# A change to a kernel

A Trainium2 kernel in raw Bass. Each change is traced through the code before it is run; then its result is given, and at the end why.

## The kernel

This version passes the check below. Parts that the changes do not touch are left out, as marked.

~~~python
from contextlib import ExitStack
import concourse.bass as bass
from concourse import mybir
P = 128
B, S, D = 2, 1024, 256
T = B * S // P
TB = T // B
KD = D // P
NK = 77
H = 16
DK = 64
HD = D // H
PAIRS = H // 2
PW = 2 * NK
# ... lines 15 to 28 left out
G4 = 512
NG = B * S // G4
NE = 8
# ... lines 32 to 65 left out
    last = min(c * P + P, HK) - 1
    return c * P // NK, last // NK - c * P // NK + 1
class Chain:
# ... lines 69 to 79 left out
    def enter(self, turn, each):
        self.at = self.n + (self.base if isinstance(self.base, int) else 0)
        self.base, self.n, self.each = self.at + turn * each, 0, each
    def leave(self, turns):
        assert self.n == self.each, (self.n, self.each)
        self.base, self.n = self.at + turns * self.each, 0
# ... lines 86 to 92 left out
def build(nc, x, ctxT, maskT, mask1, consts, small, wk0, wv0, wq0T, wo0, bo0, cw1, cw2, cw3, cw4,
          gw1, gw2, gw3, wq1, wk1, wv1, wo1, wr, w1, w3, w2, ws1, ws3, ws2, out, dbg=None):
    st = ExitStack()
    with st:
        def sb(name, cols, dt=F32, rows=P):
            return st.enter_context(nc.sbuf_tensor(name, [rows] + (cols if isinstance(cols, list) else [cols]), dt))
        def sem(name):
            return st.enter_context(nc.semaphore(name))
        ps = st.enter_context(nc.psum_tensor("ps", [P, 8, 512], F32))
        xs = sb("x_rows", [T, D])
        con = sb("consts_sb", C_N)
        par = sb("params_sb", V_N)
        ctx = sb("ctx_sb", [KD, B * NK])
        early = sb("early", 2 * NE * KD * F)
        middle = sb("middle", NE * FC * D + T * RW)
        work = sb("work", 7392)
        late = sb("late", 7168)
        mrow_u8 = sb("mask_row_u8", [B, NK], mybir.dt.uint8, 1)
        mrf = sb("mask_row_f", [B, NK], rows=1); mval = sb("mask_valid", [4], rows=1)
        masks = sb("masks", 4 * HK // 2 + B * S // 2 + B * S // 4)
        stats = sb("stats", [T, 6]); mv = sb("mean_var", [T, 2])
        vare = sb("var_eps", T); rstd = sb("rstd", T); mhalf = sb("minus_half", T)
        mx = sb("maxes", H); den = sb("den", H); rden = sb("rden", H)
        gate = sb("gates", 4); gw = sb("gate_work", 8)
        ones_bf = sb("ones_bf", P, BF16)
        up_bf = sb("upper_bf", P, BF16)
        gcx = sb("gc_x", [KD, B]); gh1 = sb("gc_h1", B); gh2 = sb("gc_h2", B, rows=64); gtan = sb("gc_tanh", B)
        cpl = sb("coupling", 4); hb = sb("half_biases", 2)
        def cut(region, at, shape):
            n = 1
            for s in shape:
                n *= s
            v = region[:, at:at + n]
            if len(shape) == 1:
                return v
            names = "abcd"[:len(shape)]
            return v.rearrange(f"p ({' '.join(names)}) -> p {' '.join(names)}", **dict(zip(names[1:], shape[1:])))
# ... lines 130 to 134 left out
        warm = cut(work, 0, [2 * P])
# ... lines 136 to 147 left out
        st_x = cut(early, 0, [KD, NG, G4])
        xng = cut(early, 4096, [NG, 4, D])
        h1 = [cut(early, 8192 + 1024 * p, [2, G4]) for p in range(2)]
        h2 = [cut(early, 10240 + 512 * p, [G4]) for p in range(2)]
        h3 = [cut(early, 11264 + 512 * p, [G4]) for p in range(2)]
        tt = [cut(early, 12288 + 512 * p, [G4]) for p in range(2)]
        cs = cut(early, 13312, [G4]); u0 = cut(early, 13824, [G4]); u1 = cut(early, 14336, [G4])
# ... lines 155 to 157 left out
        xn = [cut(work, 256 * p, [D]) for p in range(2)]
        xnT = [cut(work, 512 + 256 * p, [KD, P]) for p in range(2)]
        qT = [cut(work, 1024 + 256 * p, [KD, P]) for p in range(2)]
        xa = cut(work, 512, [2 * KD, P])
        sc = [cut(work, 1536 + HK * p, [HK]) for p in range(2)]
        pt = [cut(work, 4000 + KC * P * p, [KC, P]) for p in range(2)]
        att = cut(work, 6560, [D])
# ... lines 165 to 173 left out
        csum = cut(late, B * 2 * PW, [KD, NG])
# ... lines 175 to 178 left out
        odd = cut(late, B * 2 * PW + KD * NG, [2])
        nets = lw + 2048
        fw1 = cut(late, nets, [KD, 256]); fw2 = cut(late, nets + 512, [KD, P]); fw3 = cut(late, nets + 768, [64])
        fw4 = late[:, nets + 832:nets + 960]
        cb3 = late[:, nets + 1408:nets + 1410]
        gwt1 = cut(late, nets + 960, [KD, P]); gwt2 = cut(late, nets + 1216, [64])
        gwt3 = late[0:64, nets + 1280:nets + 1408]
        sw13 = cut(late, 0, [2, KD, F]); sw2 = cut(late, 2048, [FC, D]); xTs = cut(late, 3072, [NG, KD, G4])
        xT = [xTs[:, (o + 2) % NG, :, :] for o in range(NG)]
        sil_s = [cut(work, 3600 + 512 * p, [G4]) for p in range(4)]
        hs = [cut(work, 512, [FC, G4]), cut(masks, 1600, [FC, G4])]
        xg2 = [cut(work, 2560 + RW * p, [RW]) for p in range(4)]
        xgT2 = [cut(work, 5648 + 512 * p, [2, KD, P]) for p in range(2)]
        xg = xg2[2:4]
        xgT = [xgT2[1][:, p, :, :] for p in range(2)]
        wb = [cut(late, 3072 * p, [2, KD, F]) for p in range(2)]
        sil2 = [cut(work, 3600 + 256 * f, [2 * P]) for f in range(FC)]
        hT2 = [cut(work, 4624 * p, [FC, 2 * P]) for p in range(2)]
        sil = [cut(work, 3600 + 512 * p, [F]) for p in range(2)]
        hh = [cut(work, 4624 + 512 * p, [F]) for p in range(2)]
# ... lines 199 to 205 stand in the diff
        cmpq = cut(masks, 1280, [NE, 2]); cnt = cut(masks, 1312, [2, NE]); under = cut(masks, 1328, [2, NE, NE])
        first = cut(masks, 1456, [2, NE]); thr = cut(masks, 1472, [2, NE])
        rem, lim, far = [cut(masks, 1488 + NE * n, [NE]) for n in range(3)]
        scn = cut(masks, 1512, [2, SLOTS]); full_n = cut(masks, 1592, [1])
        scmp = cut(masks, 0, [2, SLOTS, NE]); sdif = cut(masks, 2 * SLOTS * NE, [SLOTS])
        oh = [oh0, oh1]
        m1 = sb("top1", T); m2 = sb("top2", T); r1 = sb("route_r", T)
        esum = sb("route_sum", T); ersum = sb("route_rsum", T)
        wt = [sb(f"route_w{k}", T) for k in range(2)]
        msk = sb("route_mask", [T, NE], BF16)
        sexp = sb("slot_expert_1", SLOTS)
        sei = sb("slot_expert", SLOTS, I32)
        idx = [sb(f"row_index{k}", T, U32) for k in range(2)]
        spare = work[:, 7392 - RW:7392]
        slot_meta = sb("slot_tokens", [SLOTS, 2])
        turn = sb("turn", 1)
        to = [sb(f"out_index{k}", 1, U32) for k in range(2)]
        rows_in = nc.dram_tensor("expert_rows", (SLOTS * P, RW), F32, kind="Internal").ap()
        names = """ld_x0 ld_x ld_par ld_con vo_fill ld_ctx ld_k0 ld_k1 ld_q ld_q2 ld_v0 ld_v1 ld_o ld_mask ld_bo warm_done ld_ffn ld_l1 ld_w13 ld_w2 ld_sh ld_sh2
        dve_seq act_seq pool_seq var_done rstd_done memset_done gate_done
        su_mm su_kv su_wsum su_shift su_w su_w2 su_pa su_pb su_ea su_ed su_turn su_ta su_td bo_done ones_done su1_mm su1_dve va_fill ld_va mask_done mrow_done
# ... lines 227 to 233 stand in the diff
            return i + k // 2 + (k % 2) * TB
        def ffn_group(n):
            return n // 2 % 2 + 2 * (n % 2)
        block = st.enter_context(nc.Block())
        @block.sync
        def _(sp):
            sp.dma_start(ctx[:], ctxT).then_inc(q["ld_ctx"], 16)
            def weights(dst, src, n, name):
                a, z = 4 * P * n, 4 * P * n + 4 * P
                sp.dma_start(dst[:, :, a:z], src[:, a:z].rearrange("(k p) n -> p k n", p=P)).then_inc(q[name], 16)
            def tiles(a, z, name):
                for b in range(B):
                    t = TB * b
                    sp.dma_start(xs[:, t + a:t + z, :],
                                 x[P * (t + a):P * (t + z), :].rearrange("(t p) d -> p t d", p=P)).then_inc(q[name], 16)
            wq_rows = wq0T.rearrange("(j p) n -> p j n", p=P)
            weights(wk_s, wk0, 0, "ld_k0")
            weights(wk_s, wk0, 1, "ld_k1")
            sp.dma_start(wq_s[:, 0:4, :], wq_rows[:, 0:4, :]).then_inc(q["ld_q"], 16)
            weights(wv_s, wv0, 0, "ld_v0")
            tiles(0, 2, "ld_x0")
# ... lines 255 to 261 stand in the diff
            for dst, src in ((wv1s, wv1), (wo1s, wo1)):
                sp.dma_start(dst, src.rearrange("(k p) n -> p k n", p=P)).then_inc(q["ld_l1"], 16)
            for dst, src in ((wk1s, wk1), (wq1s, wq1)):
                for k in range(KD):
                    for m in range(2):
                        sp.dma_start(dst[:, k, P * m:P * m + P].rearrange("p (r e) -> p r e", r=4),
                                     src[P * k:P * k + P, :].rearrange("p (r m e) -> p r m e", r=4, m=2)[:, :, m, :]
                                     ).then_inc(q["ld_l1"], 16)
            for dst, src in ((fw1[:], cw1.rearrange("(k p) n -> p k n", p=P)),
# ... lines 271 to 277 stand in the diff
                sp.dma_start(rows_in[s * P:(s + 1) * P, :], spare).then_inc(q["r_zero"], 16)
            sp.dma_start(out[T * P:(T + 1) * P, :], spare[:, 0:D]).then_inc(q["st_out"], 16)
            sp.wait_ge(q["n_pv"], T)
            for e in range(NE):
                sp.dma_start(w2s[:, e, :, :], w2[e].rearrange("(f p) d -> p f d", p=P)).then_inc(q["ld_w2"], 16)
            sp.wait_ge(q["su1_dve"], 2)
            for h in range(H):
                for c in range(NK * h // P, (NK * h + NK - 1) // P + 1):
                    a, z = max(NK * h, P * c), min(NK * h + NK, P * c + P)
                    sp.dma_start(va[a - P * c:z - P * c, :, c, h - heads_of(c)[0], 0:HD],
                                 vtok[a - NK * h:z - NK * h, :, HD * h:HD * h + HD]).then_inc(q["ld_va"], 16)
            sp.wait_ge(q["f_bt"], T // 2)
            sp.wait_ge(q["ld_va"], 16 * (H + KC - 1))
            for e in range(NE):
                sp.dma_start(w13[:, e, 0, :, :], w1[e].rearrange("(k p) n -> p k n", p=P)).then_inc(q["ld_w13"], 16)
                sp.dma_start(w13[:, e, 1, :, :], w3[e].rearrange("(k p) n -> p k n", p=P)).then_inc(q["ld_w13"], 16)
            sp.wait_ge(q["a_sc"], 4 * T)
            sp.dma_start(sw13[:, 0, :, :], ws1.rearrange("(k p) n -> p k n", p=P)).then_inc(q["ld_sh"], 16)
            sp.dma_start(sw13[:, 1, :, :], ws3.rearrange("(k p) n -> p k n", p=P)).then_inc(q["ld_sh"], 16)
            sp.wait_ge(q["a_pv"], T)
            sp.dma_start(sw2, ws2.rearrange("(f p) d -> p f d", p=P)).then_inc(q["ld_sh2"], 16)
# ... lines 299 to 303 left out
            for o in range(NG - 2):
                store(o)
            sp.wait_ge(q["r_scat0"], T * 16)
            sp.wait_ge(q["r_scat1"], T * 16)
# ... lines 308 to 322 left out
            def load_weights(i, k):
                j = 2 * i + k
                e = sp.value_load(sei[0:1, bass.ds(2 * j, 1)], min_val=0, max_val=NE - 1)
                for w, src in enumerate((w1, w3)):
                    sp.dma_start(wb[k][:, w, :, :], src[bass.ds(e, 1), :, :].rearrange("a (k p) n -> p (a k) n", p=P)
# ... lines 328 to 331 left out
            sp.wait_ge(q["s_h"], 2 * FC * NG)
            load_weights(0, 0)
            load_weights(0, 1)
            store(NG - 2)
            store(NG - 1)
# ... lines 337 to 350 left out
        def _(pool):
# ... lines 352 to 388 left out
            pool.wait_ge(q["r_zero"], 16 * SLOTS)
            pool.wait_ge(q["r_row"], 1)
            for k in range(2):
                pool.wait_ge(q["r_pos"], k + 1)
# ... lines 393 to 405 left out
            pool.wait_ge(q["st_out"], 16 * (NG + 1))
# ... lines 407 to 414 left out
        def _(pe):
            def mm(o, l, r, start=True, stop=True, **kw):
                return nc.tensor.matmul(o, l, r, start=start, stop=stop, **kw)
            def tr(o, i, rows=P):
                return nc.tensor.transpose(o, i, ident[0:rows, 0:rows])
            pe.wait_ge(q["warm_done"], 1)
            for n in range(4):
                mm(ps[:, 7, 0:2 * P], warm[:, 0:P], warm)
            def project(w, n):
                for j in range(4 * n, 4 * n + 4):
                    u = j // 3
                    o = ps[:, 3 * w + u, PW * (j - 3 * u):PW * (j - 3 * u) + PW]
                    for k in range(KD):
                        last = mm(o, (wk_s, wv_s)[w][:, k, P * j:P * j + P], ctx[:, k, :], k == 0, k == KD - 1)
# ... lines 429 to 439 left out
            for t in range(T):
                last = mm(ps[:, (6, 7, 0)[t // 6], NK * (t % 6):NK * (t % 6) + NK],
# ... lines 442 to 446 left out
            def unit(n):
# ... lines 448 to 452 left out
                for j in range(j0, j1):
                    for r in range(2):
                        rows = slice(64 * r, 64 * r + 64)
                        last = mm(ps[:, UNIT_BANKS[n][r], PW * (j - j0):PW * (j - j0) + PW],
# ... lines 457 to 476 left out
            def turn_out(g):
# ... lines 478 to 485 left out
                for c in (c0, c0 + 1):
                    w = min(P, HK - P * c)
                    for m in range(KD):
                        last = tr(turned(g)[0:w, c - c0, P * m:P * m + P], voT[:, b, m, P * c:P * c + w])
                last.then_inc(q["su_turn"], 1)
            def su1(w):
                pe.wait_ge(q["ld_l1"], 160)
                pe.wait_ge(q["f_a4"], 2 * w + 3)
                if w == 0:
                    for m in range(2):
                        for k in range(KD):
                            last = mm(ps[:, 7, PW * m:PW * m + PW], wk1s[:, k, P * m:P * m + P], ctx[:, k, :],
                                      k == 0, k == KD - 1)
                else:
                    for b in range(B):
                        for k in range(KD):
                            last = mm(ps[0:NK, 7, D * b:D * b + D], ctx[:, k, NK * b:NK * b + NK], wv1s[:, k, :],
                                      k == 0, k == KD - 1)
                last.then_inc(q["su1_mm"], 1)
            def xt0(i, k):
# ... lines 506 to 508 left out
                for m in range(KD):
                    last = tr(ps[:, 5, P * m:P * m + P], xn[k % 2][:, P * m:P * m + P])
                last.then_inc(q["n_tx"], 1)
            def trans_p(i, k, pre, ready, groups=(0, 1, 2)):
# ... lines 513 to 515 left out
                for j in groups:
                    c0, c1 = PTG[j]
                    after(pe, q[pre + "_pt"], 3 * t + j - 1)
                    for c in range(c0, c1):
                        w = min(P, HK - P * c)
                        last = tr(ps[0:w, first + (k + j) % 2, P * (c - c0):P * (c - c0) + P],
                                  sc[k % 2][:, P * c:P * c + w])
                    last.then_inc(q[pre + "_tp"], 1)
            def scores0(i, k, seeded=True):
# ... lines 525 to 527 left out
                for u, (a, z) in enumerate(UNITS):
# ... lines 529 to 531 left out
                    else:
                        mm(ps[:, u, 0:n], mlhs[:, p, 0:P], spread(id_bf, 1, [NK, z - a, NK]), True, True)
                    for m in range(KD):
                        last = mm(ps[:, u, 0:n], xnT[p][:, m, :], gk[:, p, m, NK * a:NK * z], False, m == KD - 1,
                                  skip_group_check=True)
                    last.then_inc(q["n_sc"], 1)
            def pv0(i, k, groups=(0, 1, 2)):
# ... lines 539 to 542 left out
                for j in groups:
                    pe.wait_ge(q["n_pt"], 3 * t + j + 1)
                    for c in range(*PTG[j]):
                        last = mm(ps[:, 6 + p, 0:D], pt[p][:, c, :], vo[:, p, c, :], c == 0, c == KC - 1)
# ... lines 547 to 582 left out
            def to_columns(n, banks):
                g = ffn_group(n)
                pe.wait_ge(q["f_xn"], 4 * n + 4)
                for m in range(KD):
                    for j in range(4):
                        last = tr(ps[:, banks[m], P * j:P * j + P], xng[:, g, j, P * m:P * m + P])
                    last.then_inc(q["f_tx"], 1)
            def net1(n, o):
                g = ffn_group(n)
                pe.wait_ge(q["f_upd"], n + 1)
                for m in range(KD):
                    last = mm(ps[:, 4 * (n % 2) + o, :], fw1[:, m, P * o:P * o + P], st_x[:, m, g, :],
                              m == 0, m == KD - 1)
                last.then_inc(q["f_l1"], 1)
            def net2(n):
                pe.wait_ge(q["f_a1"], 2 * n + 2)
                for m in range(KD):
                    last = mm(ps[:, 4 * (n % 2) + 2, :], fw2[:, m, :], h1[n % 2][:, m, :], m == 0, m == KD - 1)
                last.then_inc(q["f_l2"], 1)
            def net3(p):
                pe.wait_ge(q["f_a2"], 2 * p + 2)
                after(pe, q["f_a4"], 2 * p)
                mm(ps[0:64, 3, :], fw3[:], h2[0])
                mm(ps[64:P, 3, :], fw3[:], h2[1]).then_inc(q["f_l3"], 1)
            def net4(p):
# ... lines 608 to 610 left out
                for k in range(2):
                    rows = slice(64 * k, 64 * k + 64)
                    mm(ps[:, 7 - 4 * k, :], fw4[rows], h3[p % 2][rows, :]).then_inc(q["f_l4"], 1)
            def to_rows(n, u, bank):
                g = ffn_group(n)
                pe.wait_ge(q["f_upd"], 2 * NG + n + 5)
                for j in range(2):
                    for m in range(KD):
                        at = P * (2 * u + j)
                        last = tr(ps[:, bank, D * j + P * m:D * j + P * m + P], st_x[:, m, g, at:at + P])
# ... lines 621 to 640 left out
            def pooled(l, r, o, n):
                pe.wait_ge(q["f_gact"] if n else q["f_gcx"], n if n else 1)
                for m in range(len(l)):
                    last = mm(o, l[m], r[m], m == 0, m == len(l) - 1)
# ... lines 645 to 673 left out
            def keep_warm(n, bank):
                for _ in range(n):
                    mm(ps[:, bank, :], fw1[:, 0, 0:P], fw1[:].rearrange("p k n -> p (k n)"))
            keep_warm(2, 1)
            def columns1(i, k, x=True, a=True):
# ... lines 679 to 682 left out
                if x:
                    pe.wait_ge(q["a_xn"], n + 1)
                    for m in range(KD):
                        last = tr(ps[:, 7, P * m:P * m + P], xn[k % 2][:, P * m:P * m + P])
                if a:
                    pe.wait_ge(q["a_att"], n - 2)
                    for m in range(KD):
                        last = tr(ps[:, 7, D + P * m:D + P * m + P], att[:, P * m:P * m + P])
                last.then_inc(q["a_tx"], 1)
            def queries(i, k, x=True, a=True):
                n = 2 * i + k
                pe.wait_ge(q["a_xt"], n + 1)
                if x:
                    for o in range(2):
                        for m in range(KD):
                            last = mm(ps[:, 7, P * o:P * o + P], wq1s[:, m, P * o:P * o + P], xa[:, m, :],
                                      m == 0, m == KD - 1)
                if a:
                    for m in range(KD):
                        last = mm(ps[:, 7, D:2 * D], xa[:, KD + m, :], wo1s[:, m, :], m == 0, m == KD - 1)
                last.then_inc(q["a_qm"], 1)
            def scores1(i, k, seeded=True):
# ... lines 705 to 707 left out
                for m in range(2):
                    for r in range(4):
# ... lines 710 to 712 left out
                        last = mm(ps[:, r, PW * m:PW * m + PW], qT[p][rows, m, :], kb1[rows, p, m, :],
# ... lines 714 to 716 left out
            def pv1(i, k):
# ... lines 718 to 720 left out
                for c in range(KC):
# ... lines 722 to 724 left out
                    last = mm(ps[:, 6, 17 * h0:17 * (h0 + n)], pt[p][:, c, :], va[:, p, c, 0:n, :],
# ... lines 726 to 740 left out
            for b in range(B):
                last = mm(ps[:, 4, NK * b:NK * b + NK], ones_bf[0:1, :], mrow[b])
# ... lines 743 to 746 left out
            for r in range(4):
                last = mm(ps[:, r, 0:4 * NK], ones_bf[0:1, :], spread(mrow[0], 1, [1, 4, NK]))
# ... lines 749 to 769 left out
                columns1(0, n + 1)
                if n > 2:
                    pe.wait_ge(q["f_res"], n + 2)
                trans_p(0, n - 1, "a", "_exp", (0, 1))
                queries(0, n + 1)
                trans_p(0, n - 1, "a", "_exp", (2,))
                pe.wait_ge(q["a_pt"], 3 * (n - 1) + 2)
                to_rows(n // 2 + 1, n % 2, 4 + n % 2)
                pv1(0, n - 1)
            pe.wait_ge(q["f_res"], 8)
            with pe.Fori(3, TB - 1) as i:
                step1(i, 0)
                step1(i, 1)
            step1(TB - 1, 0)
            step1(TB - 1, 1, nxt=False)
            def router_xt(o, bank):
                pe.wait_ge(q["r_xn"], 4 * o + 4)
                for m in range(KD):
# ... lines 788 to 801 stand in the diff
            pv1(TB - 1, 1)
            pe.wait_ge(q["a_sub"], 4 * T)
            router_xt(0, 0)
            pe.wait_ge(q["a_pt"], 3 * T)
# ... lines 806 to 813 stand in the diff
                for w in range(2):
                    for m in range(KD):
                        last = mm(ps[:, 2 * (n % 3) + w, :], sw13[:, w, m, P * f:P * f + P],
                                  xT[o][:, m, :], m == 0, m == KD - 1)
                    last.then_inc(q["s_h"], 1)
            def s_down(o, u):
                pe.wait_ge(q["s_hs"], 4 * o + 4)
                after(pe, q["s_res"], 2 * o + u - 1)
                for j in range(2):
                    for f in range(FC):
                        at = P * (2 * u + j)
                        last = mm(ps[:, 6 + u, D * j:D * j + D], hs[o % 2][:, f, at:at + P], sw2[:, f, :],
# ... lines 826 to 843 stand in the diff
            for t in range(1, T + 1):
# ... lines 845 to 857 stand in the diff
            s_down(1, 1)
            s_up(2, 2)
            s_up(2, 3)
            s_up(3, 0)
            s_down(2, 0)
            for f in range(1, FC):
                s_up(3, f)
            s_down(2, 1)
            def expert_of(s):
                return pe.value_load(sei[0:1, bass.ds(s, 1)], min_val=0, max_val=NE - 1)
            def d_trans(i, k):
                j = 2 * i + k
                pe.wait_ge(q[f"d_ld{k % 2}"], 32 * (i + k // 2 + 1))
                after(pe, q["d_xt"], j)
                for u in range(2):
                    for m in range(KD):
                        at = D * u + P * m
                        last = tr(ps[:, 4, at:at + P], xg2[2 * (k % 2) + u][:, P * m:P * m + P])
                last.then_inc(q["d_tx"], 1)
            def d_up(i, k, lagging=None):
# ... lines 878 to 880 left out
                for f in range(FC):
                    after(pe, q["d_hh"], 4 * j - 3 + f)
                    for w in range(2):
                        for m in range(KD):
                            last = mm(ps[:, f, 2 * P * w:2 * P * w + 2 * P],
# ... lines 886 to 891 left out
            def d_down(i, k, e=None):
# ... lines 893 to 897 left out
                for u in range(2):
                    for f in range(FC):
                        last = mm(ps[:, 7 - u, 0:D], hT2[k % 2][:, f, P * u:P * u + P],
# ... lines 901 to 907 left out
            def e_trans(i, k):
# ... lines 909 to 913 left out
                for m in range(KD):
                    last = tr(ps[:, 4, P * m:P * m + P], xg[k % 2][:, P * m:P * m + P])
                last.then_inc(q["e_tx"], 1)
            def e_up(i, k, lagging=None):
# ... lines 918 to 925 left out
                for w in range(2):
                    for m in range(KD):
                        last = mm(ps[:, 2 * p + w, :], xgT[p][:, m, :],
# ... lines 929 to 933 left out
            def e_hidden_t(i, k):
# ... lines 935 to 940 left out
                for u in range(2):
                    for f in range(2):
                        last = tr(ps[:, 5 + u, P * f:P * f + P], hh[k % 2][:, P * (2 * u + f):P * (2 * u + f) + P])
                    last.then_inc(q["e_th"], 1)
            def e_down(i, k, e=None):
# ... lines 946 to 951 left out
                for f in range(FC):
                    last = mm(ps[:, 7, 0:D], hT[k % 2][:, f, :],
# ... lines 954 to 961 left out
            pe.wait_ge(q["s_hs"], 4 * NG - 1)
            d_trans(0, 0)
            s_down(NG - 1, 0)
            s_down(NG - 1, 1)
# ... lines 966 to 992 left out
        def _(act):
            def copy(o, i):
                return nc.scalar.activation(o, i, ACT.Copy)
# ... lines 996 to 1007 left out
            for n in range(3):
                act.wait_ge(q["n_seed_mm"], n + 1)
                t0, t1 = 6 * n, min(6 * n + 6, T)
                copy(seed0[:, t0:t1, :].rearrange("p t k -> p (t k)"),
# ... lines 1012 to 1014 left out
            def even_rows(n):
                act.wait_ge(q["su_pa"], n + 1)
                copy(heads_rows(n, 0), unit_bank(n, 0)).then_inc(q["su_ea"], 1)
# ... lines 1018 to 1035 left out
            def ev_pt(i, k, pre, groups=(0, 1, 2)):
                t = 2 * i + k
                after(act, q[pre + "_pv"], t - 1)
                for j in groups:
                    c0, c1 = PTG[j]
                    act.wait_ge(q[pre + "_tp"], 3 * t + j + 1)
                    bank = ps[:, (3 if pre == "n" else 4) + (k + j) % 2, :]
                    if c1 < KC:
                        last = copy(pt[k % 2][:, c0:c1, :].rearrange("p c t -> p (c t)"), bank[:, 0:P * (c1 - c0)])
                    else:
                        copy(pt[k % 2][:, c0, :], bank[:, 0:P])
                        last = copy(pt[k % 2][0:LASTK, c0 + 1, :], bank[0:LASTK, P:2 * P])
# ... lines 1048 to 1053 left out
            def seeds0(i, k, units):
                t = 2 * i + k
                if units[0] == 0:
                    act.wait_ge(q["n_seeds"], 3)
                    copy(pick[:, k % 2, :], seed0[:, bass.ds(tile_of(i, k), 1), :].rearrange("p a n -> p (a n)")
                         ).then_inc(q["n_pick"], 1)
                    act.wait_ge(q["n_pick"], t)
                for u in units:
                    a, z = UNITS[u]
                    act.wait_ge(q["n_sub"], 3 * t - 2 + u)
                    copy(ps[:, u, 0:NK * (z - a)].rearrange("p (h t) -> p h t", t=NK),
# ... lines 1065 to 1171 left out
            def ev_columns(i, k, x=True, a=True):
# ... lines 1173 to 1176 left out
                copy(xa[:, c0:c1, :].rearrange("p k t -> p (k t)"), ps[:, 7, P * c0:P * c1]).then_inc(q["a_xt"], 1)
            def ev_q(i, k):
# ... lines 1179 to 1181 left out
                copy(qT[k % 2].rearrange("p k t -> p (k t)"), ps[:, 7, 0:D]).then_inc(q["a_q"], 1)
            def seeds(i, k, bands):
                t = 2 * i + k
                for u in bands:
                    a, z = BANDS[u]
                    act.wait_ge(q["a_sub"], 4 * t - 3 + u)
                    copy(ps[:, u, 0:NK * (z - a)].rearrange("p (h t) -> p h t", t=NK),
# ... lines 1189 to 1207 left out
            copy(seed.rearrange("p b t -> p (b t)"), ps[:, 4, 0:B * NK]).then_inc(q["seed_row"], 1)
# ... lines 1209 to 1216 left out
                step1(i, 0)
                step1(i, 1)
            step1(TB - 1, 0)
            step1(TB - 1, 1, nxt=False)
            ev_columns(TB - 1, 3, x=False)
            ev_pt(TB - 1, 1, "a")
            def ev_router(o, bank):
                for m in range(KD):
                    act.wait_ge(q["r_tx"], 2 * o + m + 1)
                    copy(xT[o][:, m, :], ps[:, bank + m, :]).then_inc(q["r_ev"], 1)
            ev_router(0, 0)
            ev_columns(TB - 1, 4, x=False)
            ev_router(1, 2)
            def s_silu(o, f):
                n = 4 * o + f
                act.wait_ge(q["s_h"], 2 * n + 1)
                after(act, q["s_hs"], n - 3)
                nc.scalar.activation(sil_s[n % 4], ps[:, 2 * (n % 3), :], ACT.Silu).then_inc(q["s_sil"], 1)
# ... lines 1235 to 1246 stand in the diff
                j = 2 * i + k
                act.wait_ge(q["d_tx"], j + 1)
                after(act, q["d_h"], 4 * j - 4)
                copy(xgT2[k % 2].rearrange("p u k t -> p (u k t)"), ps[:, 4, :]).then_inc(q["d_xt"], 1)
            def d_silu(i, k):
                j = 2 * i + k
                for f in range(FC):
                    act.wait_ge(q["d_h"], 4 * j + f + 1)
                    after(act, q["d_hh"], 4 * j - 3 + f)
                    nc.scalar.activation(sil2[f], ps[:, f, 0:2 * P], ACT.Silu).then_inc(q["d_sil"], 1)
            def e_xt(i, k):
                s = 2 * i + k
                act.wait_ge(q["e_tx"], s + 1)
                if isinstance(s, int) and s < 2:
                    act.wait_ge(q["d_h"], 4 * DOUBLES - 4)
                else:
                    act.wait_ge(q["e_h"], 2 * (s - 1))
                copy(xgT[k % 2].rearrange("p k t -> p (k t)"), ps[:, 4, 0:D]).then_inc(q["e_xt"], 1)
            def e_ht(i, k):
# ... lines 1266 to 1270 left out
                copy(hT[k % 2][:, 0:2, :].rearrange("p f t -> p (f t)"), ps[:, 5, 0:2 * P]).then_inc(q["e_hTa"], 1)
# ... lines 1272 to 1307 left out
        @block.vector
        def _(dve):
            v = nc.vector
            seq = Chain(dve, q["dve_seq"])
            def norm_stats(tile):
                seq.mark(v.bn_stats(stats[:, tile, :], xs[:, tile, :]))
            def norm(o, tile):
                return v.tensor_scalar(o, xs[:, tile, :], mv[:, tile, 0:1], rstd[:, tile:tile + 1]
                                       if isinstance(tile, int) else rstd[:, bass.ds(tile, 1)],
                                       ALU.subtract, ALU.mult)
            def variances(n):
                a, z = NORMS[n]
                seq.sync()
                for b in range(B):
                    for t in range(TB * b + 2 * a, TB * b + 2 * z):
                        seq.mark(v.bn_aggr(mv[:, t, :], stats[:, t, :]))
                seq.sync()
                v.tensor_scalar(quarters(vare[:])[:, :, a:z, :], quarters(mv[:, :, 1])[:, :, a:z, :], EPS, None,
# ... lines 1326 to 1331 stand in the diff
            for p in range(2):
                seq.mark(v.memset(pt[p][:, KC - 1, :], 0.0))
            seq.sync()
            for p in range(2):
                seq.mark(v.memset(pt[p][BO_ROW:BO_ROW + 1, KC - 1, :], 1.0))
            dve.wait_ge(q["ld_par"], 16)
            seq.mark(v.tensor_scalar(hb[:, 0:1], par[:, V_GB3:V_GB3 + 1], 0.5, None, ALU.mult))
            seq.mark(v.tensor_scalar(hb[:, 1:2], par[:, V_CB4:V_CB4 + 1], 0.5, None, ALU.mult))
            def keys_values(w, u):
                j0, j1 = 3 * u, min(3 * u + 3, PAIRS)
                col, o = ((V_BK, ks), (V_BV, vs))[w]
                dve.wait_ge(q["su_mm"], 3 * w + u + 1)
                v.tensor_tensor(o[:, j0:j1, :], ps[:, 3 * w + u, 0:PW * (j1 - j0)].rearrange("p (j n) -> p j n", n=PW),
                                spread(par[:, col + j0:col + j1], 2, [P, j1 - j0, PW]), ALU.add).then_inc(q["su_kv"], 1)
            def shifts(j0):
                seq(v.tensor_tensor(shift[:, j0:j0 + 4], par[:, V_BQ + j0:V_BQ + j0 + 4], wsum[:, j0:j0 + 4], ALU.subtract))
                v.tensor_scalar(shift[:, j0:j0 + 4], shift[:, j0:j0 + 4], 1.0 / D, None, ALU.mult
                                ).then_inc(q["su_shift"], 1)
# ... lines 1350 to 1395 left out
            def su1_build(w):
                dve.wait_ge(q["su1_mm"], w + 1)
                if w == 0:
                    src = ps[:, 7, 0:2 * PW].rearrange("p (m b t) -> p m b t", m=2, b=B)
                    for b in range(B):
                        for m in range(2):
                            last = v.tensor_tensor(kb1[:, b, m, :].rearrange("p (h t) -> p h t", h=2),
                                                   spread(src[:, m, b, :], 1, [P, 2, NK]), spread(odd, 2, [P, 2, NK]), ALU.mult)
# ... lines 1404 to 1406 left out
            def soft(i, k, pre):
                t = 2 * i + k
                after(dve, q[pre + "_tp"], 3 * t - 3)
                if pre == "n":
                    for u, (a, z) in enumerate(UNITS):
                        dve.wait_ge(q["n_sc"], 3 * t + u + 1)
                        n = z - a
                        src = ps[:, u, 0:NK * n].rearrange("p (h t) -> p h t", h=n)
                        seq(v.tensor_reduce(mx[:, a:z], src, AX.X, ALU.max))
                        v.tensor_tensor(sc[k % 2][:, NK * a:NK * z].rearrange("p (h t) -> p h t", h=n), src,
                                        spread(mx[:, a:z], 2, [P, n, NK]), ALU.subtract).then_inc(q["n_sub"], 1)
                else:
                    for u in (0, 2):
                        dve.wait_ge(q["a_sc"], 4 * t + u + 2)
                        src = ps[:, u:u + 2, 0:4 * NK].rearrange("p c (h t) -> p c h t", h=4)
                        top = mx[:, 4 * u:4 * u + 8].rearrange("p (c h) -> p c h", c=2)
                        seq(v.tensor_reduce(top, src, AX.X, ALU.max))
                        o = sc[k % 2][:, 4 * NK * u:4 * NK * (u + 2)].rearrange("p (c h t) -> p c h t", c=2, h=4)
                        v.tensor_tensor(o, src, spread(top, 3, [P, 2, 4, NK]), ALU.subtract).then_inc(q["a_sub"], 2)
# ... lines 1426 to 1504 left out
            dve.wait_ge(q["f_upd"], NG)
# ... lines 1506 to 1526 left out
            def ffn_out(n, u, bank, turn):
# ... lines 1528 to 1530 left out
                v.scalar_tensor_tensor(xx, ps[:, bank, :], gate[:, 2:3], xx, ALU.mult,
# ... lines 1532 to 1594 left out
            dve.wait_ge(q["rstd_done"], 8)
            xn0(3, 2, "a")
            norm_stats(tile_of(3, -2))
            step1(3, 1)
            with dve.Fori(4, TB - 1) as i:
                seq.enter(i - 4, 8)
                step1(i, 0)
                step1(i, 1)
            seq.leave(TB - 5)
            tiles_of = [[t + j for t in GROUPS[2 * n:2 * n + 2] for j in range(4)] for n in range(2)]
            step1(TB - 1, 0, nxt=False)
            variances(8)
            step1(TB - 1, 1, nxt=False, last=True)
            att1(TB - 1, 0)
            normed(9, tiles_of[0], lambda t: xn4[:, t, :], "r_xn")
            res1(TB - 1, 0, last=True)
            norm_stats(tile_of(TB - 1, 0))
            att1(TB - 1, 1)
# ... lines 1613 to 1624 stand in the diff
                dve.wait_ge(q["s_sil"], n + 1)
                after(dve, q["s_y"], 2 * o - 2)
                v.tensor_tensor(hs[o % 2][:, f, :], sil_s[n % 4], ps[:, 2 * (n % 3) + 1, :],
                                ALU.mult).then_inc(q["s_hs"], 1)
            def s_out(o, u):
                dve.wait_ge(q["s_y"], 2 * o + u + 1)
                t = GROUPS[o] + 2 * u
                xx = xs[:, t:t + 2, :].rearrange("p t d -> p (t d)")
                v.scalar_tensor_tensor(xx, ps[:, 6 + u, :], gw[:, 0:1], xx, ALU.mult, ALU.add).then_inc(q["s_res"], 1)
                dve.wait_ge(q["s_res"], 2 * o + u + 1)
            full = [P, T, NE]
            rev = spread(con[:, C_RE:C_RE + NE], 1, full)
            def one_hot(o, scores, top):
                seq(v.tensor_reduce(top[:], scores[:], AX.X, ALU.max))
                seq(v.tensor_tensor(ra[:], scores[:], spread(top[:], 2, full), ALU.is_equal))
                seq(v.tensor_tensor(ra[:], ra[:], rev, ALU.mult))
                seq(v.tensor_reduce(r1[:], ra[:], AX.X, ALU.max))
                seq(v.tensor_tensor(o[:], ra[:], spread(r1[:], 2, full), ALU.is_equal))
            flat = "p t e -> p (t e)"
            def slots():
                dve.wait_ge(q["r_rank"], 1)
# ... lines 1646 to 1675 left out
                for k in range(2):
                    v.tensor_copy(idx[k][:], (m1, m2)[k][:]).then_inc(q["r_pos"], 1)
# ... lines 1678 to 1680 left out
                                    ALU.is_le))
                seq(v.tensor_reduce(scn[:], scmp[:], AX.X, ALU.add))
                seq(v.tensor_tensor(sdif[:], scn[:, 1, :], scn[:, 0, :], ALU.subtract))
                seq(v.scalar_tensor_tensor(sdif[:], scn[:, 1, :], 0.0, sdif[:], ALU.is_gt, ALU.mult))
                seq(v.tensor_tensor(sexp[:], scn[:, 0, :], sdif[:], ALU.add))
                v.tensor_scalar(sei[:], sexp[:], -1.0, None, ALU.add).then_inc(q["r_exp"], 1)
                dve.wait_ge(q["r_exp"], 1)
            def route_weights():
                dve.wait_ge(q["r_e"], 1)
                seq.mark(v.tensor_reduce(esum[:], esc[:], AX.X, ALU.add))
                for k in range(2):
                    seq.mark(v.tensor_tensor((ra, lg2)[k][:], esc[:], oh[k][:], ALU.mult))
                seq.sync()
                seq.mark(v.reciprocal(ersum[:], esum[:]))
                for k in range(2):
                    seq.mark(v.tensor_reduce(wt[k][:], (ra, lg2)[k][:], AX.X, ALU.add))
                seq.sync()
                seq.mark(v.scalar_tensor_tensor(trow[:, :, D + 1], wt[1][:], gw[:, 1:2], ersum[:], ALU.mult, ALU.mult))
# ... lines 1699 to 1712 stand in the diff
            seq.mark(v.tensor_copy(trow[:, :, D], con[:, C_TK:C_TK + T]))
            seq(v.scalar_tensor_tensor(lg2[:].rearrange(flat), oh[0][:].rearrange(flat), -BIG,
# ... lines 1715 to 1730 stand in the diff
            s_out(1, 1)
            s_prod(2, 2)
            s_prod(2, 3)
            s_prod(3, 0)
            s_out(2, 0)
            for f in range(1, FC):
                s_prod(3, f)
            s_out(2, 1)
            s_out(3, 0)
            s_out(3, 1)
            def meta_of(s, rows, ready, each=1):
                meta = slot_meta[:, bass.ds(s, 1), :].rearrange("p a n -> p (a n)")
                v.scalar_tensor_tensor(meta[:, 1:2], rows[:, D + 3:D + 4], sexp[:, bass.ds(s, 1)],
                                       rows[:, D + 2:D + 3], ALU.is_equal, ALU.mult).then_inc(q["e_pick"], 1)
                v.tensor_copy(meta[:, 0:1], rows[:, D:D + 1])
                dve.wait_ge(q["e_pick"], s + 1)
                v.tensor_tensor(meta[:, 1:2], meta[:, 1:2], rows[:, D + 1:D + 2], ALU.add).then_inc(q[ready], each)
            def weighted(s, k, ready, count, rows):
# ... lines 1749 to 1822 left out
def kernel(**inputs):
# ... lines 1824 to 1856 left out
    arrays = {
# ... lines 1858 to 1869 left out
        "wr": a["L1_ffn_w_router"], "w1": a["L1_ffn_w1"], "w3": a["L1_ffn_w3"], "w2": a["L1_ffn_w2"],
# ... lines 1871 to 1882 left out
~~~

## The check

Each version is built for the chip and then run in the instruction-level simulator with its race detector on. The run must end, and the outputs must be finite and agree with the reference within bounds. A version can fail by a data race, a semaphore race, a deadlock, NaN or inf, wrong values, a read of memory that it has not written, or a refusal by the build. The simulator fills memory that was never written with NaN and refuses most reads of bytes that still belong to an earlier tile. The race detector takes semaphore waits and drains, with what follows from them, as order. Queue order serves between TensorE's matmuls and transposes, except in the row-tile case below; on another engine it does not order a compute instruction's write after an earlier compute instruction's read, whatever the distance. It also counts as data races, when nothing orders them, two engines on one PSUM bank and 32-partition quadrant, reads included; two matmuls from different row tiles of one tiling mode into one bank and quadrant; and two Pool instructions in which different Q7 cores both read or both write the same 16 partitions, the cores being counted from each operand's start partition. A wait on an engine's compute instruction covers its earlier compute instructions. Most reads of SBUF or PSUM bytes last written under another tensor's name are refused, padding included.

## Change 1, to the kernel above

~~~diff
--- before.py
+++ after.py
@@ -199,7 +199,8 @@
         hT = [cut(work, 512 * p, [FC, P]) for p in range(2)]
         yo = [cut(work, 1024 + 256 * p, [D]) for p in range(2)]
         seed = cut(masks, 3700, [B, NK])
-        wrs = sb("w_router", [KD, NE])
+        wrs = sb("w_router", [KD, 32])
+        lgT = cut(work, 6816, [G4])
         lg, lg2, ra, oh0, oh1, esc, rank = [cut(masks, T * NE * n, [T, NE]) for n in range(7)]
         below = cut(masks, T * NE * 7, [NE, NE])
         cmp_ = cut(masks, T * NE * 9, [NE, T // 2])
@@ -227,7 +228,7 @@
         seed_mm seed_row n_seed_mm n_seeds n_pick n_seed n_xn n_tx n_xt n_sc n_sub n_exp n_p n_tp n_pt n_pv n_res
         f_xn f_tx f_ev f_gcx f_gmm f_gact f_cpl f_l1 f_l2 f_l3 f_l4 f_a1 f_a2 f_a3 f_tanh f_a4 f_prod f_sum f_upd f_bt f_res
         a_mask a_seed a_xn a_tx a_xt a_qm a_q a_sc a_sub a_exp a_tp a_pt a_pv a_att a_res
-        r_xn r_tx r_ev r_lg r_lgc r_e r_esc r_mask r_rank r_pos r_zero r_row r_scat0 r_scat1
+        r_xn r_tx r_ev r_lg r_lgT r_lgx r_lgc r_e r_esc r_mask r_rank r_pos r_zero r_row r_scat0 r_scat1
         s_h s_sil s_hs s_y s_res d_ld0 d_ld1 d_lw0 d_lw1 r_exp d_tx d_xt d_h d_sil d_hh d_y d_meta e_ld0 e_ld1 e_tx e_xt e_h e_sil e_hh e_th e_hTa e_hTv e_y e_yc e_pick e_meta e_to e_turn e_add st_out""".split()
         q = {n: sem(n) for n in names}
         def tile_of(i, k):
@@ -255,7 +256,7 @@
             weights(wv_s, wv0, 1, "ld_v1")
             sp.dma_start(wq_s[:, 4:8, :], wq_rows[:, 4:8, :]).then_inc(q["ld_q2"], 16)
             sp.dma_start(wo_s, wo0.rearrange("(j p) n -> p j n", p=P)).then_inc(q["ld_o"], 16)
-            sp.wait_ge(q["vo_fill"], 1)
+            sp.wait_ge(q["vo_fill"], 2)
             for b in range(B):
                 sp.dma_start(vo[BO_ROW:BO_ROW + 1, b, KC - 1, :], bo0).then_inc(q["ld_bo"], 16)
             tiles(2, TB, "ld_x")
@@ -271,7 +272,7 @@
                              (fw2[:], cw2.rearrange("(k p) n -> p k n", p=P)), (fw3[:], cw3), (fw4[0:64], cw4), (fw4[64:P], cw4),
                              (cb3[0:64, :], small[0:64, V_CB3:V_CB3 + 2]), (cb3[64:P, :], small[0:64, V_CB3:V_CB3 + 2]),
                              (gwt1[:], gw1.rearrange("(k p) n -> p k n", p=P)), (gwt2[:], gw2), (gwt3[:], gw3),
-                             (wrs[:], wr.rearrange("(k p) n -> p k n", p=P))):
+                             (wrs[:, :, 0:NE], wr.rearrange("(k p) n -> p k n", p=P))):
                 sp.dma_start(dst, src).then_inc(q["ld_ffn"], 16)
             sp.wait_ge(q["memset_done"], 1)
             for s in range(SLOTS):
@@ -788,14 +789,17 @@
                     for j in range(4):
                         last = tr(ps[:, bank + m, P * j:P * j + P], xn4[:, GROUPS[o] + j, P * m:P * m + P])
                     last.then_inc(q["r_tx"], 1)
-            def logits(o, bank):
-                pe.wait_ge(q["r_ev"], 2 * o + 2)
+            def logits():
+                pe.wait_ge(q["r_ev"], 2 * NG)
+                for m in range(KD):
+                    for o in range(NG):
+                        last = mm(ps[32 * o:32 * o + 32, 6, :], wrs[:, m, :], xT[o][:, m, :], m == 0, m == KD - 1)
+                last.then_inc(q["r_lg"], 1)
+            def logit_rows():
+                pe.wait_ge(q["r_lgT"], 1)
                 for j in range(4):
-                    at = NE * (4 * (o % 2) + j)
-                    for m in range(KD):
-                        last = mm(ps[:, bank, at:at + NE], xT[o][:, m, P * j:P * j + P], wrs[:, m, :],
-                                  m == 0, m == KD - 1)
-                last.then_inc(q["r_lg"], 1)
+                    last = tr(ps[:, 7, P * j:P * j + P], lgT[:, P * j:P * j + P])
+                last.then_inc(q["r_lgx"], 1)
             columns1(TB - 1, 3, x=False)
             trans_p(TB - 1, 1, "a", "_exp")
             queries(TB - 1, 3, x=False)
@@ -806,8 +810,6 @@
             columns1(TB - 1, 4, x=False)
             router_xt(1, 2)
             queries(TB - 1, 4, x=False)
-            logits(0, 5)
-            logits(1, 5)
             def s_up(o, f):
                 n = 4 * o + f
                 after(pe, q["s_hs"], n - 2)
@@ -826,18 +828,22 @@
                                   f == 0, f == FC - 1)
                 last.then_inc(q["s_y"], 1)
             pe.wait_ge(q["ld_sh"], 32)
+            pe.wait_ge(q["r_ev"], 2)
             s_up(0, 0)
+            pe.wait_ge(q["r_ev"], 4)
             s_up(0, 1)
             pe.wait_ge(q["a_res"], T)
             router_xt(2, 6)
-            pe.wait_ge(q["r_lgc"], 1)
-            router_xt(3, 4)
-            pe.wait_ge(q["r_ev"], 2 * NG)
             s_up(0, 2)
-            logits(2, 6)
-            logits(3, 6)
+            pe.wait_ge(q["r_ev"], 2 * NG - 2)
+            router_xt(3, 6)
             s_up(0, 3)
+            logits()
             s_up(1, 0)
+            logit_rows()
+            s_up(1, 1)
+            pe.wait_ge(q["ld_sh2"], 16)
+            s_down(0, 0)
             pe.wait_ge(q["r_mask"], 1)
             rhs = msk[:].rearrange("p t e -> p (t e)")
             mm(ps[:, 7, 0:T * NE], up_bf[:], rhs, True, True, skip_group_check=True)
@@ -845,13 +851,10 @@
                 last = mm(ps[:, 7, t * NE:(T + 1) * NE], ones_bf[:], rhs[:, 0:(T + 1 - t) * NE], False, True,
                           skip_group_check=True)
             last.then_inc(q["r_rank"], 1)
-            pe.wait_ge(q["ld_sh2"], 16)
-            s_down(0, 0)
-            s_up(1, 1)
+            s_up(1, 2)
+            s_up(1, 3)
             pe.wait_ge(q["r_pos"], 1)
             s_down(0, 1)
-            s_up(1, 2)
-            s_up(1, 3)
             s_up(2, 0)
             s_down(1, 0)
             s_up(2, 1)
@@ -1235,12 +1238,18 @@
             s_silu(0, 0)
             s_silu(0, 1)
             ev_router(2, 6)
-            ev_router(3, 4)
             s_silu(0, 2)
+            ev_router(3, 6)
             s_silu(0, 3)
+            act.wait_ge(q["r_lg"], 1)
+            copy(lgT, ps[:, 6, :]).then_inc(q["r_lgT"], 1)
+            s_silu(1, 0)
+            s_silu(1, 1)
             act.wait_ge(q["r_esc"], 1)
             nc.scalar.activation(esc[:], esc[:], ACT.Exp).then_inc(q["r_e"], 1)
-            for o in range(1, NG):
+            s_silu(1, 2)
+            s_silu(1, 3)
+            for o in range(2, NG):
                 for f in range(FC):
                     s_silu(o, f)
             def d_xt(i, k):
@@ -1326,6 +1335,7 @@
                                 ALU.add).then_inc(q["var_done"], 1)
             v.memset(warm, 0.0).then_inc(q["warm_done"], 1)
             v.memset(vo[64:P, :, KC - 1, :], 0.0).then_inc(q["vo_fill"], 1)
+            v.memset(wrs[:], 0.0).then_inc(q["vo_fill"], 1)
             seq.mark(v.memset(spare, 0.0))
             seq.mark(v.memset(ones_bf[:], 1.0))
             seq.mark(v.memset(den[:], 0.0))
@@ -1613,12 +1623,13 @@
             res1(TB - 1, 1, last=True)
             norm_stats(tile_of(TB - 1, 1))
             variances(9)
-            def logits_in(n):
-                dve.wait_ge(q["r_lg"], 2 * n + 2)
-                lg4 = lg[:].rearrange("p (a b t) e -> p a b t e", a=2, b=2)[:, :, n, :, :]
-                v.tensor_copy(lg4, ps[:, 5 + n, 0:8 * NE].rearrange("p (a t e) -> p a t e", a=2, e=NE)
-                              ).then_inc(q["r_lgc"], 1)
-                dve.wait_ge(q["r_lgc"], n + 1)
+            def logits_in():
+                dve.wait_ge(q["r_lgx"], 1)
+                lg4 = lg[:].rearrange("p (a b t) e -> p a b t e", a=2, b=2)
+                src = ps[:, 7, :].rearrange("p (t b a e) -> p b a t e", t=4, b=2, a=2)
+                for b in range(2):
+                    v.tensor_copy(lg4[:, :, b, :, :], src[:, b, :, :, 0:NE]).then_inc(q["r_lgc"], 1)
+                dve.wait_ge(q["r_lgc"], 2)
             def s_prod(o, f):
                 n = 4 * o + f
                 dve.wait_ge(q["s_h"], 2 * n + 2)
@@ -1699,14 +1710,14 @@
                 seq(v.tensor_tensor(wt[0][:], wt[0][:], wt[1][:], ALU.subtract))
                 v.scalar_tensor_tensor(trow[:, :, D + 2], wt[0][:], gw[:, 1:2], ersum[:], ALU.mult,
                                        ALU.mult).then_inc(q["r_row"], 1)
-            logits_in(0)
             normed(10, tiles_of[1], lambda t: xn4[:, t, :], "r_xn")
             s_prod(0, 0)
             seq.mark(v.tensor_scalar(gw[:, 0:1], gate[:, 3:4], 1.0 / 3.0, None, ALU.mult))
             seq(v.tensor_scalar(gw[:, 1:2], gate[:, 3:4], 2.0 / 3.0, None, ALU.mult))
             s_prod(0, 1)
             s_prod(0, 2)
-            logits_in(1)
+            s_prod(0, 3)
+            logits_in()
             one_hot(oh[0], lg, m1)
             v.tensor_tensor(esc[:], lg[:], spread(m1[:], 2, full), ALU.subtract).then_inc(q["r_esc"], 1)
             seq.mark(v.tensor_scalar(trow[:, :, D + 3], r1[:], -1.0, float(NE + 1), ALU.mult, ALU.add))
@@ -1715,16 +1726,15 @@
                                        lg[:].rearrange(flat), ALU.mult, ALU.add))
             one_hot(oh[1], lg2, m2)
             v.tensor_tensor(msk[:], oh[0][:], oh[1][:], ALU.add).then_inc(q["r_mask"], 1)
-            s_prod(0, 3)
+            s_prod(1, 0)
             route_weights()
-            s_prod(1, 0)
+            s_prod(1, 1)
+            s_out(0, 0)
             slots()
-            s_out(0, 0)
+            s_prod(1, 2)
             slot_experts()
-            s_prod(1, 1)
+            s_prod(1, 3)
             s_out(0, 1)
-            s_prod(1, 2)
-            s_prod(1, 3)
             s_prod(2, 0)
             s_out(1, 0)
             s_prod(2, 1)
~~~

### Trace

1. The hunks, in order.
 - `wrs` grows from [KD, 8] to [KD, 32]. New `lgT = cut(work, 6816, [G4])` covers work columns 6816..7328.
 - New semaphores are `r_lgT` and `r_lgx`.
 - SP waits `vo_fill` ≥ 2 instead of 1, and the router weights land in `wrs[:, :, 0:NE]`.
 - PE: `logits()` writes bank 6 in four partition quadrants. `logit_rows()` transposes `lgT` into bank 7. `router_xt(3, ...)` moves from banks 4,5 to 6,7. `s_up`/`s_down` are reordered, with added `r_ev` waits 2, 4 and 6.
 - ACT: `ev_router(3, 6)`, a copy of bank 6 to `lgT`, and reordered silus and Exp.
 - DVE: a memset of `wrs`, one `logits_in()` from bank 7, and reordered `s_prod`/`s_out`.

2. `wrs` padding. Do columns 8..31 hold data before PE reads them? `v.memset(wrs[:], 0.0)` is the second `vo_fill` increment. SP waits for 2 before the later `ld_ffn` DMA writes columns 0..7. The PE wait on that load is not printed for the router, but other `ld_ffn` users precede it. The bytes are written under the same name.

3. `logits()` operands. The stationary operand is [128, 32] and the moving one [128, 512], both F32. Outputs start at partitions 0, 32, 64 and 96, one bank each. The row tile is the same for all, since K = 128. The Trainium skill's PSUM page makes the zero region bank × written quadrant. So `start` at m=0 for o=1 leaves o=0's bits alone, and m=1 accumulates correctly in each quadrant. All 128 partitions × 512 columns are written.

4. Layout. `lgT` partition is 32o+e and column is 128j+p. After the transposes, bank 7 column is 128j+32o+e. The read pattern `(t b a e)` with t=4, b=2, a=2, e=32 gives o = 2b+a. The old code put group o at b = o//2, a = o%2 in `lg`, which matches. `0:NE` drops the padding.

5. Banks.
 - s_up n=0 uses 0,1 after `r_ev` 2. n=1 uses 2,3 after `r_ev` 4. n=2 uses 4,5, whose attention transposes were evacuated under `a_pt` ≥ 3*T; the old bank 5 logits are gone.
 - `router_xt(2, 6)` follows `a_res` ≥ T. `router_xt(3, 6)` follows `r_ev` ≥ 6.
 - `logits()` into bank 6 follows `r_ev` ≥ 8, which frees 7 as well.
 - `logit_rows` waits `r_lgT`, so `s_down(0, 0)` into bank 6 follows the ACT read.
 - The rank matmuls in bank 7 follow `r_mask`, which DVE raises after `logits_in`. `s_down(0, 1)` in bank 7 follows `r_pos`.
 No bank overlap is left open.

6. Deadlock walk.
 - PE s_up(0,3) needs `s_hs` 1. s_up(1,0) needs 2 and s_up(1,1) needs 3. s_down(0,0) needs 4, and DVE runs s_prod(0,3) before `logits_in()`.
 - ACT waits `r_lg` after s_silu(0,3), and PE issues `logits()` right after s_up(0,3). s_silu(1,1) needs `s_h` 11, from s_up(1,1) after `logit_rows`. Exp then waits `r_esc`, which DVE raises after bank 7 is ready.
 - PE s_up(1,2) needs 4 and s_up(1,3) needs 5, from s_prod(1,0) before `route_weights`. s_up(2,0) needs 6, from s_prod(1,1).
 - s_out(0,0) needs `s_y` 1, before rank. s_out(0,1) needs `s_y` 2, after `r_pos`, which `slots()` has already raised.
 - s_prod(2,0) waits `s_y` 2, which is met. The chain moves.

7. Reordered DVE writes. `hs[1]` is masks 1600..3648. With SLOTS = 39, `scn` is 1512..1590 and `full_n` is at 1592, so router scratch ends at 1593. `esc` at 640..768 is read in `route_weights` before `sdif` at 624 is written.

8. Space: `wrs` adds 192 bytes per partition. C_N and V_N are not printed, so the total cannot be formed.

9. `lgT` neighbours in `work`. `att` is 6560..6816, ending exactly where `lgT` begins. `xgT2[1]` ends at 6672. `xg2` is 2560 + 4·RW and meets `sil_s` at 3600, so RW = 260; the columns used, up to D+3, agree. Then `spare = work[:, 7392 - RW:7392]` is 7132..7392. `lgT` at 6816..7328 overlaps it in columns 7132..7328, 196 columns on all partitions.

10. Who uses `spare`? DVE zeroes it, then SP issues 39 `sp.dma_start(rows_in[...], spare).then_inc(q["r_zero"], 16)` and one `sp.dma_start(out[T * P:...], spare[:, 0:D]).then_inc(q["st_out"], 16)`. Each reads the overlap. The new writer is ACT `copy(lgT, ps[:, 6, :])`. Is the copy ordered after those reads?
 - `r_zero` is waited by Pool, `pool.wait_ge(q["r_zero"], 16 * SLOTS)`, next to `r_row`. DVE raises `r_row` in `route_weights`, later than the copy, and nothing from that Pool point leads back to it.
 - `st_out` is waited by Pool at 16*(NG+1), after all stores, much later.
 - ACT's wait is `r_lg`, raised by PE. PE's printed waits include `r_ev`, `a_res`, `ld_sh`, `s_hs`. None carries a completion of the spare DMAs.

11. Does `ld_sh`, issued later on the same SP queue, cover them? The Trainium skill's DMA page says that, within one queue of one SDMA engine, a later descriptor's completion implies the earlier one finished reading. On silicon the bytes would then be safe, and in time the reads are long past. It also says the ordering an author has is the completion semaphore. The check counts semaphore waits and drains. The kernel's own style agrees: SP waits `ld_va` before issuing the `w13` loads on the same queue. SP lines 299-303 are left out; printed lines give no wait on `r_zero` there.

12. Weighing. Arithmetic, banks and wait cycles close. What stays open is the ACT write of `lgT` over `spare` while two groups of DMA reads have no completion wait leading to ACT. Values would likely come out right, so the failure would be an ordering report rather than wrong numbers. Less likely are a space refusal and a pass, should an unprinted wait or queue order cover the reads. The forecast is a data race between the `spare` DMA reads and the `lgT` copy.

Verdict before the run: it fails with a data race (chance of passing: 36 in 100).

### Result

The version passed the check. It also gave the right result on a Trainium2 chip.

## Why change 1 passed

A near version failed with a data race:

~~~text
PsumBankConflict: PSUM bank conflict (core 0): PE WRITE(ps) and the earlier Activation READ(ps) both use PSUM bank 2, partitions 0-31, and nothing orders them: the earlier instruction is Activation instruction #446 and engine PE is only synchronized with Activation instructions through #445.
Prior Instruction I-4233 : ACT Activation wait:S[r_tx]>=3 out=[dt.float32@late_set+6144:[[7168, 128], [1, 512]]] in=[dt.float32@ps_set+1024:[[4096, 128], [1, 512]], 0, 1, 0] func=ActivationFunctionType.Copy  update:S[r_ev]++1
[cut]
~~~

From that version to this one:

~~~diff
--- before.py
+++ after.py
@@ -829,5 +829,7 @@
                 last.then_inc(q["s_y"], 1)
             pe.wait_ge(q["ld_sh"], 32)
+            pe.wait_ge(q["r_ev"], 2)
             s_up(0, 0)
+            pe.wait_ge(q["r_ev"], 4)
             s_up(0, 1)
             pe.wait_ge(q["a_res"], T)
~~~

The easiest place to break was the start of the shared-expert matmuls. The change removes `logits(0, 5)` and `logits(1, 5)`, and with them `pe.wait_ge(q["r_ev"], 2 * o + 2)`, which stood before `s_up(0, 0)` with values 2 and 4. `router_xt(1, 2)` fills banks 2 and 3, ACT empties them in `ev_router(1, 2)`, and `s_up(0, 1)` overwrites them.

The near version lacks both waits. Its message names Activation #446, `wait:S[r_tx]>=3`, reading bank 2: that is o=1, m=0. PE knows Activation only through #445, likely the `ev_columns(TB - 1, 4, x=False)` copy behind the `a_xt` wait in `queries`. The PE write is likely `s_up(0, 1)`. Here `pe.wait_ge(q["r_ev"], 4)` covers both copies, so banks 2 and 3 are free. The wait for 2 is likely redundant, since `ev_router(0, 0)` precedes that `ev_columns` copy on ACT; not run alone.

The deciding rule comes from the check and the message: two engines on one bank and quadrant need a semaphore order. The Trainium skill's PSUM page makes the overlap an error on silicon too; the near version on a chip is not run.

The trace in hindsight. Steps 10 to 12 made the false finding: "None carries a completion of the spare DMAs". Step 11 had the line against it and set it aside. The `spare` reads and the `sw13` loads are issued by SP in that order, all over 128 partitions, so likely on the same 16 engines and queue. The Trainium skill's DMA page says a later descriptor's completion guarantees that an earlier one has finished reading. `pe.wait_ge(q["ld_sh"], 32)` then precedes `logits()`, whose `r_lg` precedes the `lgT` copy. The hazard is a write after a read, the case that guarantee covers; the `ld_va` wait cited as house style guards `w13` loads and proves nothing here. The passing version has no such fault, although no message shows which order the checker used.

Step 5 rightly read the waits for 2 and 4, but never listed the removed `logits` waits that they replace, nor noted that `a_xt` already covers banks 0 and 1. Its other bank counts, and those of steps 4, 6 and 9, recount correctly.

To carry over. When a matmul block is moved away, list its semaphore waits and check each later PE write to the banks they freed. For a write over the source of an old DMA, check whether a completed later DMA on the same queue and the same engines already proves the reads finished.
